# Four graph-attention layers with residuals and a layer norm over batched graphs

A Trainium2 kernel in raw Bass, and a series of changes to it. Each change is traced through the code, then its result is given.

The kernel works on groups of four 128-node graphs and runs the bodies `entry`, `first`, a `Fori` loop of `steady`, `last` and `drain`. In turn t, stream "A" (layer 0 attention) handles group t and stream "B" (layer 2 attention) handles group t - 1, while the steps of layers 1 and 3 and the projections come after the attention steps. The Tensor engine fills eight PSUM banks in a planned order. The Scalar and Vector engines empty the banks, Pool does bias rows, penalties and the residual add into `x_3`, and the sync queue loads inputs, spreads `kt` into `kt_diag` and stores `x_out`. Explicit semaphores such as `filled`, `weighed`, `inverted`, `x_biased` and `stored` order producers and consumers, including pairs on the same engine.

## The inputs

The reference program's inputs, by name, type and shape:

~~~text
x: float32 [128, 128, 256]
adj: float32 [128, 128, 128]
L0_gnn_Wq: float32 [256, 256]
L0_gnn_bq: float32 [256]
L0_gnn_Wk: float32 [256, 256]
L0_gnn_bk: float32 [256]
L0_gnn_Wv: float32 [256, 256]
L0_gnn_bv: float32 [256]
L0_gnn_Wo: float32 [256, 256]
L0_gnn_bo: float32 [256]
L0_gnn_gamma: float32 [256]
L0_gnn_beta: float32 [256]
L1_gnn_fc_w: float32 [256, 256]
L1_gnn_fc_b: float32 [256]
L1_gnn_q_w: float32 [1, 256]
L1_gnn_q_b: float32 [1]
L1_gnn_k_w: float32 [1, 256]
L1_gnn_k_b: float32 [1]
L2_gnn_W_q: float32 [256, 256]
L2_gnn_b_q: float32 [256]
L2_gnn_W_k: float32 [256, 256]
L2_gnn_b_k: float32 [256]
L2_gnn_W_v: float32 [256, 256]
L2_gnn_b_v: float32 [256]
L2_gnn_w_g: float32 [512]
L2_gnn_b_g: float32 []
L3_gnn_W_fc: float32 [256, 256]
L3_gnn_b_fc: float32 [256]
L3_gnn_w_q: float32 [256, 1]
L3_gnn_b_q: float32 [1]
L3_gnn_w_k: float32 [256, 1]
L3_gnn_b_k: float32 [1]
~~~

## The kernel

This version passes the check below. Parts that the changes do not touch are left out, as marked.

~~~python
import concourse.bass as bass
from concourse import mybir
from contextlib import ExitStack
F32 = mybir.dt.float32
F32R = mybir.dt.float32r
ALU = mybir.AluOpType
ACT = mybir.ActivationFunctionType
AX = mybir.AxisListType
P = 128
GROUP = 4
HEADS, HEAD_DIM = 8, 32
HALF = 4
UNITS = GROUP * 2
KT = 2
BANKS = 8
ADJ_MIN, ADJ_EPS, LN_EPS, PENALTY, SLOPE = 1e-8, 1e-9, 1e-5, 1e9, 0.01
SCALE = 1.0 / float(HEAD_DIM) ** 0.5
OFFSET = {"A": 0, "B": 1}
TURN, USE, FINISH, SPLIT = 2, 3, 4, 5
SCORE_BANK = {"A": 0, "B": 2}
HEADS_BANK = {"A": 4, "B": 6}
def attention_steps(streams):
    for position in range(2 * (UNITS - 1) + 1 + SPLIT + 1):
        for stage, lag in (("scores", 0), ("weigh", 1), ("turn", TURN), ("use", USE),
                           ("finish", FINISH), ("split", SPLIT)):
            for stream in streams:
                unit, odd = divmod(position - lag - OFFSET[stream], 2)
                if not odd and 0 <= unit < UNITS:
                    yield stage, stream, unit
class Body:
    def __init__(self, has_in, has_mid, has_tail):
        self.has_in, self.has_mid, self.has_tail = has_in, has_mid, has_tail
        self.streams = ("A",) * has_mid + ("B",) * has_tail
    def tensor_steps(self):
        steps = [s for s in attention_steps(self.streams) if s[0] in ("scores", "turn", "use")]
        present = {"in": self.has_in, "mid": self.has_mid, "tail": self.has_tail}
        return steps + [step for when, *step in BETWEEN if present[when]]
    def fills(self):
        out = []
        for step, stream, n in self.tensor_steps():
            if step in ("scores", "turn"):
                out.append(((step, stream, n), SCORE_BANK[stream] + n % 2))
            elif step == "use":
                if n % 2 == 0:
                    out.append((("heads", stream, n // 2), HEADS_BANK[stream] + n // 2 % 2))
            else:
                out.append(((step, stream, n), BETWEEN_BANK[step, stream, n]))
        return out
def between():
    tiles, graphs = range(KT), range(GROUP)
    plan = [("mid", "out_proj", "0", graphs), ("tail", "turn_back", "2", graphs),
            ("tail", "turn_x", "3", tiles), ("tail", "fc", "3", graphs), ("tail", "spread_k", "3", [0]),
            ("mid", "turn_x", "1", tiles), ("mid", "fc", "1", graphs), ("mid", "spread_k", "1", [0]),
            ("in", "turn_x", "0", tiles), ("in", "k", "0", tiles), ("in", "q", "0", tiles),
            ("tail", "turn_p", "3", [0]), ("tail", "mix", "3", graphs),
            ("mid", "turn_p", "1", [0]), ("mid", "mix", "1", graphs),
            ("in", "v", "0", graphs),
            ("mid", "turn_x", "2", tiles), ("mid", "k", "2", tiles), ("mid", "q", "2", tiles),
            ("mid", "v", "2", graphs), ("mid", "turn_rows", "2", range(2))]
    return [(when, step, layer, n) for when, step, layer, ns in plan for n in ns]
BETWEEN = between()
BETWEEN_BANK = {step[1:]: i % BANKS for i, step in enumerate(BETWEEN)}
class Banks:
    def __init__(self, fills, start, held):
        self.place, self.start, self.before = {}, start, {}
        self.count = [0] * BANKS
        held = {b: (key, back) for b, (key, back) in held.items()}
        for key, bank in fills:
            self.place[key] = (bank, self.count[bank])
            self.before[key] = held.get(bank)
            self.count[bank] += 1
            held[bank] = (key, 0)
        self.held = {b: (key, back + 1) for b, (key, back) in held.items()}
    def bank(self, *key):
        return self.place[key][0]
    def after(self, *key):
        bank, n = self.place[key]
        return self.start[bank] + n + 1
def build_kernel(nc, ins, out):
    GRAPHS, NODES, DIM = ins["x"].shape
    assert NODES == P and DIM == KT * P and GRAPHS % GROUP == 0
    GROUPS = GRAPHS // GROUP
    WIDE = DIM + 2
# ... lines 84 to 86 left out
    with ExitStack() as ctx:
        def sb(name, shape, dt=F32):
            return ctx.enter_context(nc.sbuf_tensor(name, shape, dt))
        def sem(name):
            return ctx.enter_context(nc.semaphore(name))
        ctx.enter_context(nc.allow_non_contiguous_dma(reason="weight columns, once"))
        bank = [ctx.enter_context(nc.psum_tensor(f"bank{b}", [P, 512], F32)) for b in range(BANKS)]
# ... lines 94 to 141 left out
        SOURCE = {"q0": "L0_gnn_Wq", "k0": "L0_gnn_Wk", "v0": "L0_gnn_Wv", "o0": "L0_gnn_Wo", "f1": "L1_gnn_fc_w",
                  "q2": "L2_gnn_W_q", "k2": "L2_gnn_W_k", "v2": "L2_gnn_W_v", "f3": "L3_gnn_W_fc"}
        RAW_ORDER = list(SOURCE)
# ... lines 145 to 156 left out
        CONSTANTS = 10
# ... lines 158 to 196 left out
        def column(name):
            return ins[name].rearrange("(k p) -> p k", p=P)
        def row(name):
            return ins[name].partition_broadcast(P)
# ... lines 201 to 216 left out
        SMALL_DONE = 16 * len(small)
        TURNED, DIRECT = ("q0", "k0", "v0", "o0", "f1"), ("q2", "k2", "v2", "f3")
        both = range(KT)
        ACT_STEPS = ([("hi", n, k) for n in TURNED for k in both] + [("w3_t", "", k) for k in both]
                     + [("hi", n, "all") for n in DIRECT] + [("hi", "soul", "all")]
                     + [("hi", "qk" + n, k) for n in "13" for k in both])
        DVE_STEPS = ([("lo", n, k) for n in TURNED for k in both] + [("lo", n, "all") for n in DIRECT]
# ... lines 224 to 228 left out
        SETUP_DONE = len(DVE_STEPS)
# ... lines 230 to 236 left out
        def following(body, banks, turns=1):
            start = [n + turns * c for n, c in zip(banks.start, banks.count)]
            return Banks(body.fills(), start, banks.held)
        SETUP = (("setup", "", 0), 0)
# ... lines 241 to 247 left out
        def run(eng, task):
            task(entry, -1, in_entry)
            task(first, 0, in_first)
            with eng.Fori(1, GROUPS - 1) as t:
                start = [in_steady.start[b] + (t - 1) * in_steady.count[b] for b in range(BANKS)]
                task(steady, t, Banks(steady.fills(), start, in_first.held))
            task(last, GROUPS - 1, in_last)
            task(drain, GROUPS, in_drain)
        LAYER_GROUP = {"0": 1, "1": 0, "2": 0, "3": -1}
        def group_of(name, where, t):
            if where in ("A", "B"):
                return t if where == "A" else t - 1
            return {"out_proj": t, "turn_back": t - 1}.get(name, t + LAYER_GROUP[where])
# ... lines 261 to 282 left out
        def wait_drained(pe, banks, t, *key):
            former, back = banks.before[key]
            if former[0] != "setup":
                pe.wait_ge(*last_reader(former, t - back))
        def cols(n, width=P):
            return slice(n * width, (n + 1) * width)
        block = ctx.enter_context(nc.Block())
        @block.sync
        def _(sp):
            for n in RAW_ORDER:
                sp.dma_start(raw[n], ins[SOURCE[n]].rearrange("(k p) e -> p k e", p=P)).then_inc(raw_landed, 16)
            def spread(stream, g):
                for k in range(KT):
                    sp.wait_ge(kt_ready[stream], KT * g + k + 1)
                    for h in range(HALF):
                        part = slice(h * HEAD_DIM, (h + 1) * HEAD_DIM)
                        sp.dma_start(kt_diag[stream][part, k, :, h, :],
                                     kt[stream][part, k, :].rearrange("p (g n) -> p g n", g=GROUP)
                                     ).then_inc(kd_landed[stream], 16)
            def turn(body, t, banks):
                if body.has_in:
                    if body.has_mid:
                        sp.wait_ge(summed, GROUP * (t + 1))
                    sp.dma_start(x_in[:, :, :], x_dram[t + 1]).then_inc(x_landed, 16)
                    if body.has_mid:
                        sp.wait_ge(penalty_ready["1"], t + 1)
                        sp.wait_ge(adj2_ready, t + 1)
                        sp.wait_ge(penalty_ready["3"], t + 1)
                    sp.dma_start(adj[:, :, :], adj_dram[t + 1]).then_inc(adj_landed, 16)
                    spread("A", t + 1)
                if body.has_tail:
                    sp.wait_ge(out_ready, GROUP * t)
                    sp.dma_start(out_dram[t - 1], x_out[:, :, :]).then_inc(stored, 16)
                if body.has_mid:
                    spread("B", t)
            run(sp, turn)
            sp.wait_ge(stored, 16 * GROUPS)
        @block.gpsimd
        def _(pool):
# ... lines 322 to 330 left out
            def everywhere(cell, shape=(P, GROUP, P)):
                return cell[:, :].unsqueeze(2).broadcast_to(list(shape))
            def make_penalty(layer, g):
                pool.tensor_tensor(penalty[layer][:, :, :], everywhere(one), adj[:, :, :], ALU.subtract
                                   ).then_inc(one_minus[layer], 1)
                pool.wait_ge(one_minus[layer], g + 1)
                pool.tensor_tensor(penalty[layer][:, :, :], penalty[layer][:, :, :], everywhere(big), ALU.mult
                                   ).then_inc(penalty_ready[layer], 1)
            def add_row(layer, row_tile, banks):
                key = ("turn_x", layer, KT - 1)
                pool.wait_ge(filled[banks.bank(*key)], banks.after(*key))
                x = resid[layer]
                pool.tensor_tensor(x[:, :, :], x[:, :, :], row_tile[:, :].unsqueeze(1).broadcast_to([P, GROUP, DIM]),
                                   ALU.add).then_inc(x_biased[layer], 1)
            def spread_inverse(u, g_no):
                g, half = divmod(u, 2)
                pool.wait_ge(inverted["A"], UNITS * g_no + u + 1)
                pool.tensor_tensor(inv_wide[:, u % 2, :].rearrange("p (h d) -> p h d", h=HALF),
                                   inv_den["A"][:, g, half * HALF:(half + 1) * HALF].unsqueeze(2).broadcast_to(
                                       [P, HALF, HEAD_DIM]), everywhere(one, (P, HALF, HEAD_DIM)), ALU.mult
                                   ).then_inc(inv_spread, 1)
            def turn(body, t, banks):
                if body.has_mid:
                    for u in range(UNITS):
                        spread_inverse(u, t)
                    if body.has_tail:
                        pool.wait_ge(masked["1"], GROUP * t)
                    make_penalty("1", t)
                    if body.has_tail:
                        pool.wait_ge(weighed["B"], UNITS * t)
                    pool.tensor_tensor(adj_2[:, :, :], adj[:, :, :], everywhere(adj_eps), ALU.add
                                       ).then_inc(adj2_ready, 1)
                    for pair in range(2):
                        gs = slice(2 * pair, 2 * pair + 2)
                        pool.wait_ge(moments_ready, GROUP * t + 2 * pair + 2)
                        pool.tensor_tensor(rstd[:, gs], moments[:, gs, 1], ln_eps[:, :].broadcast_to([P, 2]), ALU.add
                                           ).then_inc(var_ready, 1)
                        pool.wait_ge(var_ready, 2 * t + pair + 1)
                        pool.tensor_tensor(rstd[:, gs], rstd[:, gs], minus_half[:, :].broadcast_to([P, 2]), ALU.pow
                                           ).then_inc(rstd_ready, 1)
                if body.has_tail:
                    pool.wait_ge(x_biased["2"], t)
                    pool.wait_ge(x3_scaled, GROUP * t)
                    pool.tensor_tensor(x_3[:, :, :], x_3[:, :, :], x_2[:, :, :], ALU.add).then_inc(x3_ready, 1)
                    add_row("3", rows["b3"], banks)
                if body.has_mid:
                    if body.has_tail:
                        pool.wait_ge(masked["3"], GROUP * t)
                    make_penalty("3", t)
                    add_row("1", rows["b1"], banks)
                if body.has_in:
                    pool.wait_ge(adj_landed, 16 * (t + 2))
                    if body.has_mid:
                        pool.wait_ge(weighed["A"], UNITS * (t + 1))
                    add_row("0", out_bias, banks)
                    pool.tensor_scalar(adj_0[:, :, :], adj[:, :, :], ADJ_MIN, 1.0, ALU.max, ALU.mult
                                       ).then_inc(adj0_ready, 1)
                if body.has_mid:
                    add_row("2", rows["b2"], banks)
            pool.wait_ge(small_landed, SMALL_DONE)
            pool.wait_ge(setup_dve, SETUP_DONE)
            pool.wait_ge(const_ready, CONSTANTS)
            run(pool, turn)
        @block.scalar
        def _(act):
# ... lines 396 to 398 left out
            for n in TURNED:
                for k in range(KT):
                    b = setup.bank("t_" + n, k)
                    act.wait_ge(filled[b], setup.after("t_" + n, k))
                    act.activation(w_hi[n][:, k, 0:DIM], bank[b][:, 0:DIM], ACT.Copy).then_inc(setup_act, 1)
            for k in range(KT):
                b = setup.bank("t_f3", k)
# ... lines 406 to 408 left out
            for n in DIRECT:
                act.activation(w_hi[n][:, :, 0:DIM], raw[n], ACT.Copy).then_inc(setup_act, 1)
            act.wait_ge(small_landed, SMALL_DONE)
            act.activation(w_hi["v2"][:, :, DIM:WIDE], soul_w[:, :, :], ACT.Copy, scale=-1.0).then_inc(setup_act, 1)
            for n in "13":
                for k in range(KT):
# ... lines 415 to 418 left out
            def attend(stage, s, u, body, g_no, banks):
                g, half = divmod(u, 2)
                if stage == "weigh":
                    b = banks.bank("scores", s, u)
                    act.wait_ge(maxed[s], UNITS * g_no + u + 1)
                    for h in range(HALF):
                        last = act.activation(e[s][:, u % 2, cols(h)], bank[b][:, cols(h)], ACT.Exp,
                                              bias=neg_max[s][:, u % 2, h:h + 1], scale=-1.0)
                        if h == HALF - 1:
                            last.then_inc(exped[s], 1)
                elif stage == "turn":
                    b = banks.bank("turn", s, u)
                    act.wait_ge(filled[b], banks.after("turn", s, u))
                    act.activation(pt[s][:, u % 2, :], bank[b][:, :], ACT.Copy
                                   ).then_inc(pt_ready[s], 1)
                elif stage == "finish" and half == 1:
                    b = banks.bank("heads", s, g)
                    act.wait_ge(filled[b], banks.after("heads", s, g))
                    if s == "A":
                        act.activation(inv_den_t[:, g % 2, :], bank[b][:, DIM:2 * DIM], ACT.Copy
                                       ).then_inc(inv_t_ready, 1)
                    else:
                        act.activation(ot["B"][:, g, :], bank[b][:, 0:DIM], ACT.Copy
                                       ).then_inc(ot_ready["B"], 1)
                elif stage == "split" and half == 1 and s == "A":
                    act.wait_ge(ot_ready["A"], GROUP * g_no + g + 1)
                    act.activation(ot_hi[:, g, :], ot["A"][:, g % 2, :], ACT.Copy).then_inc(ot_hi_ready, 1)
            def x_hi(layer, banks):
                for k in range(KT):
                    b = banks.bank("turn_x", layer, k)
                    act.wait_ge(filled[b], banks.after("turn_x", layer, k))
                    act.activation(xt_hi[xt_of[layer]][:, k, :], bank[b][:, :], ACT.Copy
                                   ).then_inc(xt_hi_ready[layer], 1)
            def copy_fc(layer, banks):
                for g in range(GROUP):
                    b = banks.bank("fc", layer, g)
                    act.wait_ge(filled[b], banks.after("fc", layer, g))
                    act.activation(fp[layer][:, g, :], bank[b][:, 0:WIDE], ACT.Copy
                                   ).then_inc(fp_ready[layer], 1)
            def exp_fc(layer, g_no):
                act.wait_ge(f_maxed[layer], g_no + 1)
                for g in range(GROUP):
                    last = act.activation(logits[layer][:, g, :], logits[layer][:, g, :], ACT.Exp,
                                          bias=f_neg_max[layer][:, g:g + 1], scale=-1.0,
                                          accum_out=f_den[layer][:, g:g + 1])
                last.then_inc(f_exped[layer], 1)
            def copy_p(layer, banks):
                b = banks.bank("turn_p", layer, 0)
                act.wait_ge(filled[b], banks.after("turn_p", layer, 0))
                act.activation(fpt[layer][:, :, :].rearrange("p g n -> p (g n)"), bank[b][:, :], ACT.Copy
                               ).then_inc(fpt_ready[layer], 1)
            def copy_qk(layer, s, g_no, banks):
                for k in range(KT):
                    b = banks.bank("k", layer, k)
                    act.wait_ge(filled[b], banks.after("k", layer, k))
                    if not (isinstance(g_no, int) and g_no == 0):
                        act.wait_ge(kd_landed[s], 16 * HALF * KT * g_no)
                    act.activation(kt[s][:, k, :], bank[b][:, :], ACT.Identity,
                                   bias=bias_cols["k" + layer][:, k:k + 1]
                                   ).then_inc(kt_ready[s], 1)
                for k in range(KT):
                    b = banks.bank("q", layer, k)
                    act.wait_ge(filled[b], banks.after("q", layer, k))
                    act.activation(qt[s][:, k, :], bank[b][:, :], ACT.Identity,
                                   bias=bias_cols["q" + layer][:, k:k + 1], scale=-SCALE
                                   ).then_inc(qt_ready[s], 1)
            def copy_v(layer, s, width, banks):
                for g in range(GROUP):
                    b = banks.bank("v", layer, g)
                    act.wait_ge(filled[b], banks.after("v", layer, g))
                    act.activation(v[s][:, g, 0:width], bank[b][:, 0:width], ACT.Copy
                                   ).then_inc(v_ready[s], 1)
            def turn(body, t, banks):
                g_of = {"A": t, "B": t - 1}
                for stage, s, u in attention_steps(body.streams):
                    attend(stage, s, u, body, g_of[s], banks)
                if body.has_tail:
                    x_hi("3", banks)
                    copy_fc("3", banks)
                if body.has_mid:
                    x_hi("1", banks)
                    copy_fc("1", banks)
                if body.has_tail:
                    exp_fc("3", t - 1)
                if body.has_in:
                    x_hi("0", banks)
                    copy_qk("0", "A", t + 1, banks)
                if body.has_mid:
                    exp_fc("1", t)
                if body.has_tail:
                    copy_p("3", banks)
                if body.has_mid:
                    copy_p("1", banks)
                if body.has_in:
                    copy_v("0", "A", DIM, banks)
                if body.has_mid:
                    x_hi("2", banks)
                    copy_qk("2", "B", t, banks)
                    copy_v("2", "B", WIDE, banks)
                    for k in range(2):
                        b = banks.bank("turn_rows", "2", k)
                        act.wait_ge(filled[b], banks.after("turn_rows", "2", k))
                        act.activation(ac_rows[k][:, :], bank[b][0:4, :], ACT.Copy
                                       ).then_inc(ac_rows_ready, 1)
            act.wait_ge(setup_dve, SETUP_DONE)
            run(act, turn)
        @block.vector
        def _(dve):
            def low_part(out_tile, src, hi_tile):
                return dve.tensor_tensor(out_tile, src, hi_tile.bitcast(F32), ALU.subtract)
            dve.wait_ge(raw_landed, 16 * len(RAW_ORDER))
            for n in TURNED:
                for k in range(KT):
                    b = setup.bank("t_" + n, k)
                    dve.wait_ge(setup_act, act_step["hi", n, k])
                    low_part(w_lo[n][:, k, 0:DIM], bank[b][:, 0:DIM], w_hi[n][:, k, 0:DIM]
                             ).then_inc(setup_dve, 1)
            for n in DIRECT:
                dve.wait_ge(setup_act, act_step["hi", n, "all"])
                low_part(w_lo[n][:, :, 0:DIM], raw[n], w_hi[n][:, :, 0:DIM]).then_inc(setup_dve, 1)
            dve.wait_ge(small_landed, SMALL_DONE)
            dve.wait_ge(setup_act, act_step["hi", "soul", "all"])
            dve.scalar_tensor_tensor(w_lo["v2"][:, :, DIM:WIDE], soul_w[:, :, :], -1.0,
                                     w_hi["v2"][:, :, DIM:WIDE].bitcast(F32), ALU.mult, ALU.subtract
                                     ).then_inc(setup_dve, 1)
            for n in "13":
                for k in range(KT):
                    b = setup.bank("qk" + n, k)
                    dve.wait_ge(setup_act, act_step["hi", "qk" + n, k])
                    dve.scalar_tensor_tensor(w_lo["f" + n][:, k, DIM:WIDE], bank[b][:, 0:2], -1.0,
                                             w_hi["f" + n][:, k, DIM:WIDE].bitcast(F32), ALU.mult, ALU.subtract
                                             ).then_inc(setup_dve, 1)
            dve.memset(soul_b[:, 1:2], 0.0).then_inc(setup_dve, 1)
            for n in ("q0", "q2"):
                dve.tensor_scalar(bias_cols[n][:, :], bias_cols[n][:, :], -SCALE, None, ALU.mult
                                  ).then_inc(setup_dve, 1)
            dve.wait_ge(setup_dve, dve_step["zero", "", ""])
            dve.tensor_scalar(soul_b[:, :], soul_b[:, :], -1.0, None, ALU.mult).then_inc(setup_dve, 1)
            for n in "13":
                b = setup.bank("c" + n, 0)
                dve.wait_ge(filled[b], setup.after("c" + n, 0))
                dve.tensor_tensor(qk_b[n][:, :], bank[b][:, 0:2], qk_b[n][:, :], ALU.add
                                  ).then_inc(setup_dve, 1)
                dve.wait_ge(setup_dve, dve_step["sum", n, ""])
                dve.tensor_scalar(qk_b[n][:, :], qk_b[n][:, :], -1.0, None, ALU.mult).then_inc(setup_dve, 1)
            b = setup.bank("out_bias", 0)
            dve.wait_ge(filled[b], setup.after("out_bias", 0))
            dve.tensor_tensor(out_bias[:, :], bank[b][:, 0:DIM], out_bias[:, :], ALU.add
                              ).then_inc(setup_dve, 1)
            def attend(stage, s, u, g_no, banks):
                g, half = divmod(u, 2)
                if stage == "scores":
                    b = banks.bank("scores", s, u)
                    dve.wait_ge(filled[b], banks.after("scores", s, u))
                    dve.tensor_reduce(neg_max[s][:, u % 2, :], bank[b][:, :].rearrange("p (h n) -> p h n", h=HALF),
                                      axis=AX.X, op=ALU.min).then_inc(maxed[s], 1)
                elif stage == "weigh":
                    if u == 0:
                        dve.wait_ge(adj0_ready if s == "A" else adj2_ready, g_no + 1)
                    dve.wait_ge(exped[s], UNITS * g_no + u + 1)
                    for h in range(HALF):
                        last = dve.tensor_tensor_reduce(
                            out=pr[s][:, u % 2, cols(h)], in0=e[s][:, u % 2, cols(h)], in1=weight_of[s][:, g, :],
                            scale=1.0, scalar=0.0, op0=ALU.mult, op1=ALU.add,
                            accum_out=den[s][:, u % 2, h:h + 1])
                    last.then_inc(weighed[s], 1)
                elif stage == "turn":
                    dve.wait_ge(weighed[s], UNITS * g_no + u + 1)
                    dve.reciprocal(inv_den[s][:, g, half * HALF:(half + 1) * HALF], den[s][:, u % 2, :]
                                   ).then_inc(inverted[s], 1)
                elif stage == "finish" and half == 1 and s == "A":
                    b = banks.bank("heads", s, g)
                    dve.wait_ge(inv_t_ready, GROUP * g_no + g + 1)
                    dve.tensor_tensor(ot["A"][:, g % 2, :], bank[b][:, 0:DIM], inv_den_t[:, g % 2, :], ALU.mult
                                      ).then_inc(ot_ready["A"], 1)
                elif stage == "split" and half == 1 and s == "A":
                    dve.wait_ge(ot_hi_ready, GROUP * g_no + g + 1)
                    low_part(ot_lo[:, g, :], ot["A"][:, g % 2, :], ot_hi[:, g, :]).then_inc(ot_lo_ready, 1)
            def x_lo(layer, g_no, banks):
                for k in range(KT):
                    b = banks.bank("turn_x", layer, k)
                    dve.wait_ge(xt_hi_ready[layer], KT * g_no + k + 1)
                    s = xt_of[layer]
                    low_part(xt_lo[s][:, k, :], bank[b][:, :], xt_hi[s][:, k, :]
                             ).then_inc(xt_ready[layer], 1)
            def mask(layer, g_no, banks):
                dve.wait_ge(fp_ready[layer], GROUP * (g_no + 1))
                qk = fp[layer][:, :, DIM:WIDE]
                dve.tensor_tensor(qk, qk, qk_b[layer][:, :].unsqueeze(1).broadcast_to([P, GROUP, 2]), ALU.add
                                  ).then_inc(qk_ready[layer], 1)
                b = banks.bank("spread_k", layer, 0)
                dve.wait_ge(penalty_ready[layer], g_no + 1)
                dve.wait_ge(filled[b], banks.after("spread_k", layer, 0))
                for g in range(GROUP):
                    dve.scalar_tensor_tensor(logits[layer][:, g, :], bank[b][:, cols(g)],
                                             fp[layer][:, g, DIM:DIM + 1], penalty[layer][:, g, :],
                                             ALU.add, ALU.add).then_inc(masked[layer], 1)
                dve.wait_ge(masked[layer], GROUP * (g_no + 1))
                dve.scalar_tensor_tensor(logits[layer][:, :, :], logits[layer][:, :, :], SLOPE,
                                         logits[layer][:, :, :], ALU.mult, ALU.min).then_inc(leaked[layer], 1)
                dve.wait_ge(leaked[layer], g_no + 1)
                dve.tensor_reduce(f_neg_max[layer][:, :], logits[layer][:, :, :], axis=AX.X, op=ALU.min
                                  ).then_inc(f_maxed[layer], 1)
            def residual(layer, g_no, result, ready, banks):
                dve.wait_ge(f_exped[layer], g_no + 1)
                dve.reciprocal(f_inv[layer][:, :], f_den[layer][:, :]).then_inc(f_inverted[layer], 1)
                dve.wait_ge(f_inverted[layer], g_no + 1)
                dve.wait_ge(x_biased[layer], g_no + 1)
                for g in range(GROUP):
                    b = banks.bank("mix", layer, g)
                    dve.wait_ge(filled[b], banks.after("mix", layer, g))
                    dve.scalar_tensor_tensor(result[:, g, :], bank[b][:, 0:DIM], f_inv[layer][:, g:g + 1],
                                             resid[layer][:, g, :], ALU.mult, ALU.add
                                             ).then_inc(ready, 1)
            def turn(body, t, banks):
                g_of = {"A": t, "B": t - 1}
                for stage, s, u in attention_steps(body.streams):
                    attend(stage, s, u, g_of[s], banks)
                if body.has_mid:
                    dve.wait_ge(x_biased["0"], t + 1)
                    for i in range(GROUP + 1):
                        if i < GROUP:
                            b = banks.bank("out_proj", "0", i)
                            dve.wait_ge(filled[b], banks.after("out_proj", "0", i))
                            dve.tensor_tensor(x_1[:, i, :], bank[b][:, 0:DIM], x_in[:, i, :], ALU.add
                                              ).then_inc(summed, 1)
                        if i >= 1:
                            dve.wait_ge(summed, GROUP * t + i)
                            if i >= 2:
                                dve.wait_ge(stats_ready, GROUP * t + i - 1)
                            dve.bn_stats(stats[:, i - 1, :], x_1[:, i - 1, :]).then_inc(stats_ready, 1)
                        if i >= 2:
                            dve.bn_aggr(moments[:, i - 2, :], stats[:, i - 2, :]).then_inc(moments_ready, 1)
                if body.has_tail:
                    for g in range(GROUP):
                        b = banks.bank("turn_back", "2", g)
                        if g == 0:
                            dve.wait_ge(inverted["B"], UNITS * t)
                        dve.wait_ge(filled[b], banks.after("turn_back", "2", g))
                        dve.tensor_tensor(
                            x_3[:, g, :].rearrange("p (h d) -> p h d", h=HEADS),
                            bank[b][:, 0:DIM].rearrange("p (h d) -> p h d", h=HEADS),
                            inv_den["B"][:, g, :].unsqueeze(2).broadcast_to([P, HEADS, HEAD_DIM]), ALU.mult
                        ).then_inc(x3_scaled, 1)
                if body.has_mid:
                    for i in range(GROUP + 1):
                        if i < GROUP:
# ... lines 666 to 668 left out
                            dve.scalar_tensor_tensor(x_1[:, i, :], x_1[:, i, :], moments[:, i, 0:1],
                                                     rows["gamma"][:, :], ALU.subtract, ALU.mult
                                                     ).then_inc(centred, 1)
                            if i == 0:
                                dve.bn_aggr(moments[:, GROUP - 1, :], stats[:, GROUP - 1, :]
                                            ).then_inc(moments_ready, 1)
                        if i >= 1:
                            dve.wait_ge(centred, GROUP * t + i)
                            dve.wait_ge(rstd_ready, 2 * t + (i - 1) // 2 + 1)
                            dve.scalar_tensor_tensor(x_1[:, i - 1, :], x_1[:, i - 1, :], rstd[:, i - 1:i],
                                                     rows["beta"][:, :], ALU.mult, ALU.add
                                                     ).then_inc(x1_ready, 1)
                if body.has_tail:
                    x_lo("3", t - 1, banks)
                    mask("3", t - 1, banks)
                if body.has_mid:
                    x_lo("1", t, banks)
                    mask("1", t, banks)
                if body.has_in:
                    x_lo("0", t + 1, banks)
                if body.has_tail:
                    residual("3", t - 1, x_out, out_ready, banks)
                if body.has_mid:
                    residual("1", t, x_2, x2_ready, banks)
                    x_lo("2", t, banks)
                    dve.wait_ge(v_ready["B"], GROUP * (t + 1))
                    dve.tensor_tensor(ac_sum[:, :, :], v["B"][:, :, DIM:WIDE],
                                      soul_b[:, :].unsqueeze(1).broadcast_to([P, GROUP, 2]), ALU.add
                                      ).then_inc(ac_summed, 1)
                    dve.wait_ge(ac_summed, t + 1)
                    dve.tensor_copy(ac_cols[:, :, 0:7:6], ac_sum[:, :, :]).then_inc(ac_hi_ready, 1)
                    if body.has_tail:
                        dve.wait_ge(stored, 16 * t)
                    dve.wait_ge(ac_hi_ready, t + 1)
                    low_part(ac_cols[:, :, 1:8:6], ac_sum[:, :, :], ac_cols[:, :, 0:7:6]).then_inc(ac_ready, 1)
            dve.wait_ge(setup_dve, SETUP_DONE)
            dve.wait_ge(const_ready, CONSTANTS)
            run(dve, turn)
        @block.tensor
        def _(pe):
            def three_pass(out_ap, left_hi, left_lo, right_hi, right_lo):
                for k in range(KT):
                    pe.matmul(out_ap, left_hi(k), right_hi(k), start=(k == 0), stop=False)
                    pe.matmul(out_ap, left_lo(k), right_hi(k), start=False, stop=False)
                    last = pe.matmul(out_ap, left_hi(k), right_lo(k), start=False, stop=(k == KT - 1))
                return last
            def drained_setup(*key):
                if setup.before[key] is not None:
                    name, k = setup.before[key][0]
                    if name == "t_f3":
                        pe.wait_ge(setup_act, act_step["w3_t", "", k])
                    else:
                        pe.wait_ge(setup_dve, dve_step["lo", name[2:] if name[:2] == "t_" else name, k])
            pe.wait_ge(raw_landed, 16 * len(RAW_ORDER))
            pe.wait_ge(const_ready, 2)
# ... lines 724 to 750 left out
            drained_setup("out_bias", 0)
            pe.wait_ge(setup_dve, dve_step["lo", "o0", KT - 1])
            for j in range(KT):
                for part in (w_hi, w_lo):
# ... lines 755 to 758 left out
            def scores(s, u, g_no, t, banks):
                g, half = divmod(u, 2)
                b = banks.bank("scores", s, u)
                if u == 0:
                    pe.wait_ge(qt_ready[s], KT * (g_no + 1))
                    pe.wait_ge(kd_landed[s], 16 * HALF * KT * (g_no + 1))
                    if s == "B":
                        pe.wait_ge(ac_rows_ready, 2 * (g_no + 1))
                wait_drained(pe, banks, t, "scores", s, u)
                last = pe.matmul(bank[b][:, :], qt[s][:, half, cols(g)], kt_diag[s][:, half, g, :, :],
# ... lines 769 to 774 left out
            def turn_probabilities(s, u, g_no, t, banks):
                b = banks.bank("turn", s, u)
                pe.wait_ge(weighed[s], UNITS * g_no + u + 1)
                wait_drained(pe, banks, t, "turn", s, u)
                for h in range(HALF):
                    last = pe.transpose(bank[b][:, cols(h)], pr[s][:, u % 2, cols(h)], ident[:, :])
                last.then_inc(filled[b], 1)
            def use(s, u, g_no, t, banks):
# ... lines 783 to 786 left out
                if u == 0:
                    pe.wait_ge(v_ready[s], GROUP * (g_no + 1))
                pe.wait_ge(pt_ready[s], UNITS * g_no + u + 1)
                for h in range(HALF):
                    head = (half * HALF + h) * HEAD_DIM
# ... lines 792 to 794 left out
                if s == "A":
                    pe.wait_ge(inv_spread, UNITS * g_no + u + 1)
                    last = pe.transpose(bank[b][:, cols(2 + half)], inv_wide[:, u % 2, :], ident[:, :])
                if half == 1:
                    last.then_inc(filled[b], 1)
            X_READY = {"0": (x_landed, 16), "1": (x1_ready, GROUP), "2": (x2_ready, GROUP), "3": (x3_ready, 1)}
            def step(name, layer, n, g_no, t, banks):
# ... lines 802 to 805 left out
                if name == "turn_x":
                    ready, per_group = X_READY[layer]
                    pe.wait_ge(ready, per_group * (g_no + 1))
                    for g in range(GROUP):
                        last = pe.transpose(to[:, cols(g)], resid[layer][:, g, cols(n)], ident[:, :])
                elif name in ("q", "k"):
                    pe.wait_ge(xt_ready[layer], KT * (g_no + 1))
                    w = name + layer
                    last = three_pass(to[:, :], lambda k: w_hi[w][:, k, cols(n)], lambda k: w_lo[w][:, k, cols(n)],
                                      lambda k: xt_hi[s][:, k, :], lambda k: xt_lo[s][:, k, :])
                elif name in ("v", "fc"):
                    pe.wait_ge(xt_ready[layer], KT * (g_no + 1))
                    w = name[0] + layer
                    width = DIM if layer == "0" else WIDE
# ... lines 820 to 827 left out
                elif name == "turn_back":
                    pe.wait_ge(ot_ready["B"], GROUP * g_no + n + 1)
                    for k in range(KT):
                        last = pe.transpose(to[:, cols(k)], ot["B"][:, n, cols(k)], ident[:, :])
# ... lines 832 to 849 left out
            ATTENTION = {"scores": scores, "turn": turn_probabilities, "use": use}
            def turn(body, t, banks):
                for name, where, n in body.tensor_steps():
                    g_no = group_of(name, where, t)
                    if name in ATTENTION:
                        ATTENTION[name](where, n, g_no, t, banks)
                    else:
                        step(name, where, n, g_no, t, banks)
            pe.wait_ge(setup_dve, SETUP_DONE)
            pe.wait_ge(const_ready, CONSTANTS)
            run(pe, turn)
INPUTS = ["x", "adj", "L0_gnn_Wq", "L0_gnn_bq", "L0_gnn_Wk", "L0_gnn_bk", "L0_gnn_Wv", "L0_gnn_bv", "L0_gnn_Wo",
# ... lines 862 to 865 left out
def kernel(**inputs):
# ... lines 867 to 871 left out
    for name in INPUTS:
# ... lines 873 to 876 left out
        ins[name] = nc.dram_tensor(name + "_dram", a.shape, mybir.dt.from_np(a.dtype), kind="ExternalInput").ap()
    out = nc.dram_tensor("out_dram", arrays["x_dram"].shape, F32, kind="ExternalOutput").ap()
# ... lines 879 to 882 left out
~~~

## The check

Each version is built for the chip and then run in the instruction-level simulator with its race detector on. The run must end, and the outputs must be finite and agree with the reference within bounds. A version can fail by a data race (a PSUM bank conflict among them), a semaphore race, a deadlock, NaN or inf, wrong values, a read of memory that it has not written, or a refusal by the build. The simulator fills memory that was never written with NaN and refuses most reads of bytes that still belong to an earlier tile.

## Change 1, to the kernel above

~~~diff
--- before.py
+++ after.py
@@ -369,7 +369,6 @@
                         pool.tensor_tensor(rstd[:, gs], rstd[:, gs], minus_half[:, :].broadcast_to([P, 2]), ALU.pow
                                            ).then_inc(rstd_ready, 1)
                 if body.has_tail:
-                    pool.wait_ge(x_biased["2"], t)
                     pool.wait_ge(x3_scaled, GROUP * t)
                     pool.tensor_tensor(x_3[:, :, :], x_3[:, :, :], x_2[:, :, :], ALU.add).then_inc(x3_ready, 1)
                     add_row("3", rows["b3"], banks)
@@ -687,6 +686,8 @@
                 if body.has_in:
                     x_lo("0", t + 1, banks)
                 if body.has_tail:
+                    if body is not first and not (isinstance(t, int) and t == 1):
+                        dve.wait_ge(stored, 16 * (t - 1))
                     residual("3", t - 1, x_out, out_ready, banks)
                 if body.has_mid:
                     residual("1", t, x_2, x2_ready, banks)
@@ -697,8 +698,6 @@
                                       ).then_inc(ac_summed, 1)
                     dve.wait_ge(ac_summed, t + 1)
                     dve.tensor_copy(ac_cols[:, :, 0:7:6], ac_sum[:, :, :]).then_inc(ac_hi_ready, 1)
-                    if body.has_tail:
-                        dve.wait_ge(stored, 16 * t)
                     dve.wait_ge(ac_hi_ready, t + 1)
                     low_part(ac_cols[:, :, 1:8:6], ac_sum[:, :, :], ac_cols[:, :, 0:7:6]).then_inc(ac_ready, 1)
             dve.wait_ge(setup_dve, SETUP_DONE)
~~~

The change removes the Pool wait on `x_biased["2"]` before `x_3` takes in `x_2`, and replaces the Vector wait on `stored` late in `turn` with one before `residual("3", ...)`. Two things are to be checked: whether `add_row("2", ...)` has finished writing `x_2` before Pool reads it in every body, and whether the previous store has finished reading `x_out` before `residual` writes it.

In a body with a middle, Pool ends its turn with `add_row("2", rows["b2"], banks)`, which adds into `x_2` in place. The next turn's `x_3` add reads `x_2`. In `steady` and `last`, `make_penalty("1", t)` stands between them and waits on `one_minus`, raised by a later Pool op. `task(drain, GROUPS, in_drain)` is one group past the end, so it runs only the tail. Pool there meets only `pool.wait_ge(x3_scaled, GROUP * t)`, a Vector count. Through `residual("1", ...)` that count reaches `x_biased["1"]`, the Pool op just ahead of `add_row("2", ...)`. The read of `x_2` in `drain` is unordered against its writer.

Stores in turns 1 to t - 1 raise `stored` to 16 * (t - 1), exactly the new threshold, so `x_out` is safe.

Each GPSIMD core reads only the partitions it wrote, and the Trainium skill's GPSIMD page places the hazard at another core's partitions. That page names no hazard for this read on a chip; the race detector's rule is broken.

Verdict: it fails with a data race.

Result: the version failed with a data race.

~~~text
RaceCondition: Single-core race (core 0)
READ(x_2) without proper synchronization with prior op WRITE(x_2) which is Pool instruction #749, but this READ is only synchronized with Pool instructions through #748.
Prior Instruction I-390 :  PL TensorTensor wait:S[filled3]>=472 out=[dt.float32@x_2_set:[[1024, 128], [1, 1024]]] in=[dt.float32@x_2_set:[[1024, 128], [1, 1024]], dt.float32@row_b2_set:[[256, 128], [0, 4], [1, 256]]] op=AluOpType.add  update:S[x_biased_2]++1
Current Instruction I-392 :  PL TensorTensor wait:S[x3_scaled]>=128 out=[dt.float32@x_3_set:[[1024, 128], [1, 1024]]] in=[dt.float32@x_3_set:[[1024, 128], [1, 1024]], dt.float32@x_2_set:[[1024, 128], [1, 1024]]] op=AluOpType.add  update:S[x3_ready]++1
~~~

## Change 2, to the kernel above

~~~diff
--- before.py
+++ after.py
@@ -697,8 +697,6 @@
                                       ).then_inc(ac_summed, 1)
                     dve.wait_ge(ac_summed, t + 1)
                     dve.tensor_copy(ac_cols[:, :, 0:7:6], ac_sum[:, :, :]).then_inc(ac_hi_ready, 1)
-                    if body.has_tail:
-                        dve.wait_ge(stored, 16 * t)
                     dve.wait_ge(ac_hi_ready, t + 1)
                     low_part(ac_cols[:, :, 1:8:6], ac_sum[:, :, :], ac_cols[:, :, 0:7:6]).then_inc(ac_ready, 1)
             dve.wait_ge(setup_dve, SETUP_DONE)
~~~

The change removes the Vector engine's wait on `stored`, which stood between the two writes of `ac_cols` in bodies that have both a middle and a tail. Two things are to be checked: whether each store has finished reading `x_out` before the next turn's `residual("3", ...)` writes it, and whether the remaining wait on `stored`, at the end of `sync`, covers every store.

In turn t the sync queue issues `sp.dma_start(out_dram[t - 1], x_out[:, :, :])` and then `spread("B", t)`: KT * HALF = 8 DMAs, 16 counts each, 128 per group on `kd_landed["B"]`. Each moves a 32-partition slice, so it runs on all 16 engines. The Trainium skill's DMA page says that when a later descriptor on an engine's queue completes, an earlier one has finished reading. A full count of 128 * (t + 1) therefore means the store has read `x_out`.

In turn t + 1 the Tensor engine waits for that count, `16 * HALF * KT * (g_no + 1)` with g_no = t, before stream "B" scores. The Vector engine waits on `filled` for those scores, and again for "mix" directly before each `x_out` write. Every store in turns 1 to GROUPS - 1 has this spread behind it, so the overwrite follows the read.

Stores run in turns 1 to GROUPS, giving 16 * GROUPS counts; `sp.wait_ge(stored, 16 * GROUPS)` needs all of them. The `ac_cols` writes keep `dve.wait_ge(ac_hi_ready, t + 1)`.

Verdict: it passes the check.

Result: the version passed the check.

## Change 3, on top of change 2

~~~diff
--- before.py
+++ after.py
@@ -652,8 +652,6 @@
                 if body.has_tail:
                     for g in range(GROUP):
                         b = banks.bank("turn_back", "2", g)
-                        if g == 0:
-                            dve.wait_ge(inverted["B"], UNITS * t)
                         dve.wait_ge(filled[b], banks.after("turn_back", "2", g))
                         dve.tensor_tensor(
                             x_3[:, g, :].rearrange("p (h d) -> p h d", h=HEADS),
@@ -687,6 +685,8 @@
                 if body.has_in:
                     x_lo("0", t + 1, banks)
                 if body.has_tail:
+                    if body is not first and not (isinstance(t, int) and t == 1):
+                        dve.wait_ge(stored, 16 * (t - 1))
                     residual("3", t - 1, x_out, out_ready, banks)
                 if body.has_mid:
                     residual("1", t, x_2, x2_ready, banks)
~~~

The change removes the Vector wait on `inverted["B"]` ahead of the `x_3` scaling and adds a wait on `stored` before `residual("3", ...)`, skipped in `first` and where `t` is the integer 1. Two things are to be checked: whether the threshold `16 * (t - 1)` covers the last store that reads `x_out`, and whether every reciprocal into `inv_den["B"]` has completed before the scaling reads it.

Stores run in turns 1 to t - 1 before `residual("3", t - 1, ...)` of turn t, 16 counts each, so `16 * (t - 1)` is the full count. At t = 1 nothing has been stored. The threshold covers the last reader of `x_out`.

In `drain`, t = GROUPS, so only stream "B" runs. `attention_steps` puts unit 7's "weigh" at position 16 and its "turn" at 17, so the reciprocal directly follows the op that raises `weighed["B"]` for unit 7. The scaling loop comes next, waiting only on `filled`. That fill needs `ot_ready["B"]`, then `pt_ready["B"]`, then `weighed["B"]` at 8 * g_no + 8. The chain stops one instruction short of unit 7's reciprocal. Scalings 0 to 2 read units 0 to 5, which lie earlier; g = 3 reads units 6 and 7 of `inv_den["B"]`, and unit 7 is unordered.

The Trainium skill's VectorE page says one intervening op removes the stale read. Three scalings intervene, so by that measurement a chip reads no stale value; the race detector still demands a wait.

Verdict: it fails with a data race.

Result: the version failed with a data race.

~~~text
RaceCondition: Single-core race (core 0)
READ(inv_den_B) without proper synchronization with prior op WRITE(inv_den_B) which is DVE instruction #7274, but this READ is only synchronized with DVE instructions through #7273.
Prior Instruction I-2283 : DVE Reciprocal wait:S[weighed_B]>=256 out=[dt.float32@inv_den_B_set+28:[[32, 128], [1, 4]]] in=[dt.float32@den_B_set+4:[[8, 128], [1, 4]]]  update:S[inverted_B]++1
Current Instruction I-2291 : DVE TensorTensor wait:S[filled7]>=257 out=[dt.float32@x_3_set+768:[[1024, 128], [1, 256]]] in=[dt.float32@bank7_set:[[512, 128], [1, 256]], dt.float32@inv_den_B_set+24:[[32, 128], [1, 8], [0, 32]]] op=AluOpType.mult  update:S[x3_scaled]++1
~~~

## Change 4, on top of change 2

~~~diff
--- before.py
+++ after.py
@@ -369,7 +369,6 @@
                         pool.tensor_tensor(rstd[:, gs], rstd[:, gs], minus_half[:, :].broadcast_to([P, 2]), ALU.pow
                                            ).then_inc(rstd_ready, 1)
                 if body.has_tail:
-                    pool.wait_ge(x_biased["2"], t)
                     pool.wait_ge(x3_scaled, GROUP * t)
                     pool.tensor_tensor(x_3[:, :, :], x_3[:, :, :], x_2[:, :, :], ALU.add).then_inc(x3_ready, 1)
                     add_row("3", rows["b3"], banks)
@@ -652,8 +651,6 @@
                 if body.has_tail:
                     for g in range(GROUP):
                         b = banks.bank("turn_back", "2", g)
-                        if g == 0:
-                            dve.wait_ge(inverted["B"], UNITS * t)
                         dve.wait_ge(filled[b], banks.after("turn_back", "2", g))
                         dve.tensor_tensor(
                             x_3[:, g, :].rearrange("p (h d) -> p h d", h=HEADS),
@@ -687,6 +684,8 @@
                 if body.has_in:
                     x_lo("0", t + 1, banks)
                 if body.has_tail:
+                    if body is not first and not (isinstance(t, int) and t == 1):
+                        dve.wait_ge(stored, 16 * (t - 1))
                     residual("3", t - 1, x_out, out_ready, banks)
                 if body.has_mid:
                     residual("1", t, x_2, x2_ready, banks)
~~~

The change removes Pool's wait on `x_biased["2"]` and the Vector engine's wait on `inverted["B"]`, and adds a Vector wait on `stored` before `residual("3", ...)`. Two things are to be checked: whether the `add_row("2", ...)` write of `x_2` is complete before Pool adds `x_2` into `x_3` in every body, and whether `inv_den["B"]` is fully written before the `x_3` scaling reads it.

`add_row("2", ...)` is Pool's last op in `last` and writes `x_2`. `drain`, with t = GROUPS, has only a tail, so Pool goes straight to `pool.wait_ge(x3_scaled, GROUP * t)` and reads `x_2`. That Vector count reaches back to `x_biased["1"]`, which Pool raised one op before `add_row("2", ...)`. The `x_2` read is unordered, one fault, though each core reads only partitions it wrote.

The other fault is met first, because `x3_scaled` reaches 4 * GROUPS only after the Vector scaling of g = 3. That scaling reads `inv_den["B"]` for units 6 and 7. Its wait on `filled` leads through `ot_ready["B"]` and `pt_ready["B"]` to `weighed["B"]` at 8 * g_no + 8, raised by unit 7's last reduce. In `drain`, unit 7's reciprocal is the Vector instruction right behind that reduce, so the chain does not include it.

Three scalings lie between the reciprocal and the g = 3 read, and one intervening Vector op removes the stale read on a chip. The race detector asks for a semaphore wait and finds a race on `inv_den["B"]`.

Verdict: it fails with a data race.

Result: the version failed with a data race.

~~~text
RaceCondition: Single-core race (core 0)
READ(inv_den_B) without proper synchronization with prior op WRITE(inv_den_B) which is DVE instruction #7274, but this READ is only synchronized with DVE instructions through #7273.
Prior Instruction I-2280 : DVE Reciprocal wait:S[weighed_B]>=256 out=[dt.float32@inv_den_B_set+28:[[32, 128], [1, 4]]] in=[dt.float32@den_B_set+4:[[8, 128], [1, 4]]]  update:S[inverted_B]++1
Current Instruction I-2288 : DVE TensorTensor wait:S[filled7]>=257 out=[dt.float32@x_3_set+768:[[1024, 128], [1, 256]]] in=[dt.float32@bank7_set:[[512, 128], [1, 256]], dt.float32@inv_den_B_set+24:[[32, 128], [1, 8], [0, 32]]] op=AluOpType.mult  update:S[x3_scaled]++1
~~~

## Change 5, to the kernel above

~~~diff
--- before.py
+++ after.py
@@ -369,7 +369,6 @@
                         pool.tensor_tensor(rstd[:, gs], rstd[:, gs], minus_half[:, :].broadcast_to([P, 2]), ALU.pow
                                            ).then_inc(rstd_ready, 1)
                 if body.has_tail:
-                    pool.wait_ge(x_biased["2"], t)
                     pool.wait_ge(x3_scaled, GROUP * t)
                     pool.tensor_tensor(x_3[:, :, :], x_3[:, :, :], x_2[:, :, :], ALU.add).then_inc(x3_ready, 1)
                     add_row("3", rows["b3"], banks)
@@ -652,8 +651,6 @@
                 if body.has_tail:
                     for g in range(GROUP):
                         b = banks.bank("turn_back", "2", g)
-                        if g == 0:
-                            dve.wait_ge(inverted["B"], UNITS * t)
                         dve.wait_ge(filled[b], banks.after("turn_back", "2", g))
                         dve.tensor_tensor(
                             x_3[:, g, :].rearrange("p (h d) -> p h d", h=HEADS),
@@ -687,6 +684,8 @@
                 if body.has_in:
                     x_lo("0", t + 1, banks)
                 if body.has_tail:
+                    if body is not first and not (isinstance(t, int) and t == 1):
+                        dve.wait_ge(stored, 16 * (t - 1))
                     residual("3", t - 1, x_out, out_ready, banks)
                 if body.has_mid:
                     residual("1", t, x_2, x2_ready, banks)
~~~

The change removes the waits on `x_biased["2"]` and `inverted["B"]` and adds a Vector wait on `stored` before `residual("3", ...)`, keeping the later `stored` wait. Two things are to be checked: whether the reciprocals into `inv_den["B"]` have completed in every body before the Vector engine scales into `x_3`, and whether `x_2` holds the finished `add_row("2", ...)` sum when Pool reads it.

The Vector reciprocals write `inv_den["B"]` four heads per unit, eight units per group; scaling g reads units 2g and 2g + 1. In bodies with a middle, the `x_1` block and its waits on `summed` separate the two. `drain` has t = GROUPS and stream "B" alone, so the scaling loop directly follows unit 7's reciprocal, which itself directly follows unit 7's "weigh". The loop waits on `filled` for "turn_back". The transpose behind it waits on `ot_ready["B"]`, which rests on `pt_ready["B"]` and so on `weighed["B"]` reaching 8 * g_no + 8. Unit 6's reciprocal precedes that count; unit 7's comes one instruction after it. At g = 3 the read of `inv_den["B"]` races with unit 7's write. Scalings 0 to 2 intervene, enough on a chip, but the detector requires a wait.

`x_2` is a second fault: Pool's `x_3` add in `drain` follows `add_row("2", ...)` with only `x3_scaled` between, and that count reaches no further than `x_biased["1"]`. It is met later, since `x3_scaled` at 4 * GROUPS needs the g = 3 scaling.

Verdict: it fails with a data race.

Result: the version failed with a data race.

~~~text
RaceCondition: Single-core race (core 0)
READ(inv_den_B) without proper synchronization with prior op WRITE(inv_den_B) which is DVE instruction #7274, but this READ is only synchronized with DVE instructions through #7273.
Prior Instruction I-2284 : DVE Reciprocal wait:S[weighed_B]>=256 out=[dt.float32@inv_den_B_set+28:[[32, 128], [1, 4]]] in=[dt.float32@den_B_set+4:[[8, 128], [1, 4]]]  update:S[inverted_B]++1
Current Instruction I-2292 : DVE TensorTensor wait:S[filled7]>=257 out=[dt.float32@x_3_set+768:[[1024, 128], [1, 256]]] in=[dt.float32@bank7_set:[[512, 128], [1, 256]], dt.float32@inv_den_B_set+24:[[32, 128], [1, 8], [0, 32]]] op=AluOpType.mult  update:S[x3_scaled]++1
~~~
